# A change to a kernel

A Trainium2 kernel in raw Bass. Each change is traced through the code before it is run; then its result is given, and at the end why.

## The inputs

From the reference program:

~~~python
kernel_name = 'mk_decoder_postln_d1_seqx_r4_3c2bed'
~~~

The reference program's inputs, by name, type and shape:

~~~text
x: float32 [1, 2048, 256]
ctx_1024: float32 [1, 1601, 256]
L0_attn_W_in: float32 [256, 256]
L0_attn_b_in: float32 [256]
L0_attn_log_A: float32 [16, 16]
L0_attn_B_p: float32 [16, 16]
L0_attn_C_p: float32 [16, 16]
L0_attn_W_out: float32 [256, 256]
L0_attn_b_out: float32 [256]
L0_attn_gamma: float32 [256]
L0_attn_beta: float32 [256]
L0_xattn_Wq: float32 [256, 512]
L0_xattn_Wk: float32 [256, 512]
L0_xattn_Wv: float32 [256, 512]
L0_xattn_Wo: float32 [512, 256]
L0_xattn_bo: float32 [256]
L0_ffn_router_w: float32 [16, 256]
L0_ffn_gate_up_proj: float32 [16, 256, 512]
L0_ffn_down_proj: float32 [16, 256, 256]
L0_ffn_shared_gate_w: float32 [1024, 256]
L0_ffn_shared_up_w: float32 [1024, 256]
L0_ffn_shared_down_w: float32 [256, 1024]
~~~

## The kernel

This version passes the check below. Parts that the changes do not touch are left out, as marked.

~~~python
from contextlib import ExitStack
import concourse.bass as bass
from concourse import mybir
F32 = mybir.dt.float32
F32R = mybir.dt.float32r
I32 = mybir.dt.int32
ALU = mybir.AluOpType
ACT = mybir.ActivationFunctionType
AX = mybir.AxisListType
P = 128
S, D = 2048, 256
TILES = S // P
DK = D // P
# ... lines 14 to 21 left out
CHUNKS = S // QC
# ... lines 23 to 26 left out
def before_attention(nc, io, mem):
    K1, K2, V, ident = mem["K1"], mem["K2"], mem["V"], mem["ident"]
    with ExitStack() as ctx:
        def sb(name, shape, dt=F32):
            return ctx.enter_context(nc.sbuf_tensor(name, shape, dt))
        def sem(name):
            return ctx.enter_context(nc.semaphore(name))
        xT = sb("xT", [P, DK, S])
        z = xT[:, :, :].rearrange("p k (a n) -> p (k a) n", n=D)
        state = sb("state", [P, DK, S])
        xring = sb("xring", [P, 2, 4, D])
        w_in = sb("w_in", [P, DK, D])
        w_out = sb("w_out", [P, DK, D])
# ... lines 40 to 54 left out
        x1T, Q1, mxp, nm = mem["x1T"], mem["Q1"][0], mem["mxp"], mem["nm"]
# ... lines 56 to 106 left out
        def _(sp):
# ... lines 108 to 130 left out
            def store_x1b(g):
                sp.wait_ge(g_x1b, g + 1)
                sp.dma_start(io["x1b"].rearrange("(t p) n -> p t n", p=P)[:, 4 * g:4 * g + 4, :],
# ... lines 134 to 147 left out
        def _(pool):
# ... lines 149 to 158 left out
            def xb(g):
                pool.wait_ge(d_xring[g % 2], 16 * (g // 2 + 1))
                for t in range(4):
                    ins = pool.tensor_tensor(xring[:, g % 2, t], xring[:, g % 2, t], rows[:, 2, :], ALU.add)
                    ins.then_inc(g_xb, 1)
            def inverse(n, g, ready, done):
                pool.wait_ge(ready, 4 * (g + 1))
                link(pool.tensor_scalar(ve[:, n, 4 * g:4 * g + 4], mv[:, n, 4 * g:4 * g + 4, 1], EPS, None, ALU.add))
                pool.tensor_tensor(rstd[:, n, 4 * g:4 * g + 4], ve[:, n, 4 * g:4 * g + 4], mhalf[:], ALU.pow
                                   ).then_inc(done, 1)
            def x1b(g):
                pool.wait_ge(p_t, 4 * (g + 1))
                pool.wait_ge(a_x1, 4 * (g + 1))
                for t in range(4 * g, 4 * g + 4):
                    ins = pool.tensor_tensor(z[:, t, :], z[:, t, :], rows[:, 3, :], ALU.add)
                ins.then_inc(g_x1b, 1)
            def first(g):
                inverse(0, g, v_mv1, g_rstd1)
            def second(g):
                inverse(1, g, v_mv2, g_rstd2)
            for step, g in ((xb, 0), (xb, 1), (first, 0), (first, 1), (second, 0), (xb, 2), (first, 2), (second, 1),
                            (xb, 3), (first, 3), (x1b, 0), (second, 2), (x1b, 1), (second, 3), (x1b, 2), (x1b, 3)):
                step(g)
        @block.scalar
        def _(act):
# ... lines 184 to 202 left out
            def transposed(t):
                act.wait_ge(p_t, t + 1)
                if t < QT:
                    act.activation(x1T[:, :, t * P:(t + 1) * P], banks[t % 2][:, 0:D].rearrange("p (k n) -> p k n", k=DK),
# ... lines 207 to 210 left out
                act.activation(x1Tb[:, t % 2], banks[t % 2][:, 0:D].rearrange("p (k n) -> p k n", k=DK),
                               ACT.Copy).then_inc(a_t, 1)
                act.wait_ge(a_t, t + 1)
                act.dma_start(io["x1T"].rearrange("(k p) n -> p k n", p=P)[:, :, t * P:(t + 1) * P],
# ... lines 215 to 228 left out
        def _(dve):
# ... lines 230 to 236 left out
            dve.tensor_tensor(bB[:], cols[:, 0], cols[:, 2], ALU.mult).then_inc(prep, 1)
            dve.tensor_scalar(decay[:, 1], decay[:, 0], 1.0, None, ALU.add).then_inc(prep, 1)
# ... lines 239 to 241 left out
            for k in range(DK):
                dve.tensor_scalar(w_out[:, k], w_out[:, k], cols[:, 3, k:k + 1], None, ALU.mult).then_inc(prep, 1)
            dve.wait_ge(prep, 3)
            for n in range(8):
# ... lines 246 to 250 left out
                dve.tensor_tensor_scan(u, decay[:, 2, e:e + 1].to_broadcast([P, 512]), u,
                                       state[:, e, c * 512 - 1:c * 512] if c else 0.0,
                                       ALU.mult, ALU.add).then_inc(v_scan, 1)
# ... lines 254 to 260 left out
            def norm_a(t):
# ... lines 262 to 264 left out
                dve.tensor_tensor(z[:, t], banks[2 + t % 2][:, 0:D], rows[:, 0, :], ALU.add).then_inc(v_z, 1)
# ... lines 266 to 268 left out
            def norm_b(t):
# ... lines 270 to 272 left out
                link(dve.scalar_tensor_tensor(z[:, t], z[:, t], mv[:, 0, t, 0:1], rows[:, 1, :], ALU.subtract, ALU.mult))
                dve.scalar_tensor_tensor(z[:, t], z[:, t], rstd[:, 0, t:t + 1], xring[:, (t // 4) % 2, t % 4],
                                         ALU.mult, ALU.add).then_inc(v_b, 1)
# ... lines 276 to 278 left out
            def shifts(g):
                dve.wait_ge(g_rstd2, g + 1)
                tiles = slice(4 * g, 4 * g + 4)
                dve.scalar_tensor_tensor(shift[:, tiles], mv[:, 1, tiles, 0], -1.0, rstd[:, 1, tiles], ALU.mult, ALU.mult
# ... lines 283 to 298 left out
        def _(pe):
# ... lines 300 to 312 left out
            def out_proj(t):
# ... lines 314 to 316 left out
                for k in range(DK):
                    mm = pe.matmul(banks[2 + t % 2][:, 0:D], state[:, k, t * P:(t + 1) * P], w_out[:, k, :],
# ... lines 319 to 351 left out
            def query(_):
# ... lines 353 to 355 left out
                for k in range(DK):
                    mm = pe.matmul(banks[2][:], wq0[:, k, :], x1T[:, k, :], start=(k == 0), stop=(k == DK - 1))
# ... lines 358 to 379 left out
def attention(nc, io, mem):
    K1, K2, V, ident = mem["K1"], mem["K2"], mem["V"], mem["ident"]
    x1T, mxp, nm = mem["x1T"], mem["mxp"], mem["nm"]
    with ExitStack() as ctx:
        def sb(name, shape, dt=F32):
            return ctx.enter_context(nc.sbuf_tensor(name, shape, dt))
        def sem(name):
            return ctx.enter_context(nc.semaphore(name))
        wq = sb("wq", [P, DK, HID])
        wo = sb("wo", [P, PAIRS, D])
# ... lines 390 to 440 left out
        def _(sp):
            def queries(F, par, n):
                sp.wait_ge(a_hi, (F + 1) * 2)
                sp.sem_inc(s_free, 1)
                if n:
                    sp.wait_ge(p_qk, SEED + (F - 1) * KT)
                sp.sem_inc(s_free, 1)
                sp.dma_start(Q2[0:DH, par].bitcast(F32), Q1[par][0:DH].bitcast(F32)).then_inc(d_q2[par], 16)
            def maxima(F, par):
                sp.wait_ge(v_mT, F + 1)
                sp.sem_inc(s_free, 1)
# ... lines 452 to 454 left out
            def store(c):
                sp.wait_ge(v_x2, (c + 1) * QT)
                sp.sem_inc(s_free, 1)
                sp.dma_start(io["x2"].rearrange("(t p) n -> p t n", p=P)[:, bass.ds(c * QT, QT), :], x1[:]).then_inc(d_x2, 16)
                sp.sem_inc(s_free, 1)
            def chunk(c, first, last):
                for p in range(PAIRS):
                    F = c * PAIRS + (p + 1)
                    maxima(c * PAIRS + p, p % 2)
                    if not (last and p == PAIRS - 1):
                        queries(F, parity(p), True)
                    if p == PAIRS - 2 and not last:
                        sp.wait_ge(p_q, (c + 1) * PAIRS)
                        sp.sem_inc(s_free, 1)
                        sp.sem_inc(s_free, 1)
                        sp.dma_start(x1T[:], io["x1T"].rearrange("(k p) n -> p k n", p=P)[:, :, bass.ds((c + 1) * QC, QC)]
                                     ).then_inc(d_x1Tc, 16)
                    if p == 1 and not first:
                        store(c - 1)
                        sp.wait_ge(d_x2, c * 16)
                        sp.sem_inc(s_free, 1)
                        sp.dma_start(x1[:], io["x1b"].rearrange("(t p) n -> p t n", p=P)[:, bass.ds(c * QT, QT), :]
# ... lines 477 to 480 left out
            sp.dma_start(x1[:], io["x1b"].rearrange("(t p) n -> p t n", p=P)[:, 0:QT, :]).then_inc(d_x1c, 16)
            chunk(0, True, False)
            with sp.Fori(1, CHUNKS - 1) as c:
# ... lines 484 to 486 left out
        def _(pool):
            pool.sem_inc(g_add, G_ADDS)
# ... lines 489 to 494 left out
            def inverse(c):
                pool.wait_ge(v_mv3, (c + 1) * QT)
                pool.tensor_tensor(ve3[:], mv3[:, :, 1], eps3[:], ALU.add).then_inc(g_link3, 1)
                pool.wait_ge(g_link3, c + 1)
                pool.tensor_tensor(rstd3[:], ve3[:], mhalf3[:], ALU.pow).then_inc(g_rs3, 1)
                pool.wait_ge(g_rs3, c + 1)
            def chunk(c, first, last):
                for p in range(PAIRS):
                    shared = LAST_V if last and p == PAIRS - 1 else ()
                    for n, t in enumerate(t for t in range(2, KT) if t not in shared):
                        if p == 0 and t == KT - 1 and not first:
                            inverse(c - 1)
# ... lines 507 to 515 left out
                        pool.tensor_tensor(accG[0:r], so_far[0:r], probs[0:r, (p * KT + t) % RING], ALU.add).then_inc(g_add, 1)
            chunk(0, True, False)
            with pool.Fori(1, CHUNKS - 1) as c:
# ... lines 519 to 521 left out
        def _(act):
            act.sem_inc(a_probs, 2)
            act.sem_inc(a_av, SEED)
# ... lines 525 to 552 left out
            def chunk(c, first, last):
                for p in range(PAIRS):
                    ahead = not (last and p == PAIRS - 1)
# ... lines 556 to 565 left out
            act.sem_inc(a_hi, 2)
            chunk(0, True, False)
            with act.Fori(1, CHUNKS - 1) as c:
# ... lines 569 to 572 left out
        def _(dve):
            def q_low(F, par):
                for h in range(2):
                    dve.wait_ge(a_hi, F * 2 + (h + 1))
                    ins = dve.tensor_tensor(Q1[par][DH:P, h], mx[par][DH * h:DH * h + DH, :],
                                            Q1[par][0:DH, h].bitcast(F32), ALU.subtract).then_inc(v_lo, 1)
                dve.wait_ge(v_lo, F * 2 + 2)
                dve.sem_inc(v_mx, 1)
# ... lines 581 to 591 left out
            def max_row(F, par):
# ... lines 593 to 595 left out
                dve.sem_inc(v_misc, 1)
            def divide(c, p, i):
# ... lines 598 to 604 left out
                if i == QT - 1:
                    dve.sem_inc(v_misc, 1)
# ... lines 607 to 610 left out
                dve.tensor_tensor(oT[:, p, cols], o_raw[:, cols], rsum[:, cols], ALU.mult).then_inc(v_o, 1)
            def residual(c, i, bank):
# ... lines 613 to 615 left out
                dve.tensor_tensor(x1[:, i], bank[:, (i % 2) * D:(i % 2 + 1) * D], x1[:, i], ALU.add).then_inc(v_r, 1)
# ... lines 617 to 619 left out
                if i % 2:
                    dve.sem_inc(v_misc, 1)
                dve.bn_stats(st6[:, i], x1[:, i]).then_inc(v_link3, 1)
                dve.wait_ge(v_link3, c * QT + (i + 1))
                dve.sem_inc(v_stats, 1)
                dve.bn_aggr(mv3[:, i], st6[:, i]).then_inc(v_mv3, 1)
            def norm(c):
                dve.wait_ge(g_rs3, c + 1)
                for i in range(QT):
                    dve.tensor_scalar(x1[:, i], x1[:, i], mv3[:, i, 0:1], rstd3[:, i:i + 1], ALU.subtract, ALU.mult
                                      ).then_inc(v_x2, 1)
            def first_sum(c, p):
                dve.wait_ge(a_probs, (c * PAIRS + p) * KT + 4)
                dve.wait_ge(g_add, (c * PAIRS + p) * G_ADDS + 1)
                dve.tensor_tensor(accD[:], probs[:, (p * KT) % RING], probs[:, (p * KT + 1) % RING], ALU.add
                                  ).then_inc(v_add, 1)
            def chunk(c, first, last):
                for p in range(PAIRS):
                    ahead = not (last and p == PAIRS - 1)
                    F = c * PAIRS + (p + 1)
                    between = {1: lambda: first_sum(c, p)}
                    if p or not first:
                        before = (c, p - 1) if p else (c - 1, PAIRS - 1)
                        for i, n in enumerate(DIVIDE_AFTER):
                            between[n] = lambda i=i: divide(*before, i)
# ... lines 645 to 650 left out
                    if p == 0 and first:
                        dve.sem_inc(v_misc, 3)
# ... lines 653 to 655 left out
                    else:
                        for n in sorted(between):
                            between[n]()
                        for n, t in enumerate(LAST_V):
# ... lines 660 to 664 left out
                            else:
                                dve.wait_ge(v_add, CHUNKS * PAIRS + n)
                                dve.tensor_tensor(accL[0:r], accL[0:r], place, ALU.add).then_inc(v_add, 1)
            dve.sem_inc(v_o, SEED)
            dve.sem_inc(v_misc, SEED)
            dve.sem_inc(v_lo, 2)
            dve.sem_inc(v_mx, STEP_MX)
            dve.sem_inc(v_nm, 1)
            chunk(0, True, False)
            with dve.Fori(1, CHUNKS - 1) as c:
# ... lines 675 to 681 left out
        def _(pe):
            pe.sem_inc(p_pv, RING)
            for begun in (p_qk, p_sum, p_wo):
                pe.sem_inc(begun, SEED)
            pe.sem_inc(p_q, 1)
            pe.sem_inc(p_mx, STEP_MX - 1)
            def q_proj(pair, par):
                for k in range(DK):
                    mm = pe.matmul(mx[par][:], wq[:, k, pair * P:(pair + 1) * P], x1T[:, k, :],
# ... lines 691 to 730 left out
            def sums(c, p, use, shared=False):
# ... lines 732 to 740 left out
                for acc in parts:
                    for h in range(2):
                        mm = pe.matmul(misc[h * DH:(h + 1) * DH, :], ones[:], acc[:, h * QC:(h + 1) * QC],
                                       start=acc is parts[0], stop=acc is parts[-1])
                mm.then_inc(p_sum, 1)
            def output(c, a):
# ... lines 747 to 749 left out
                for i in (2 * a, 2 * a + 1):
                    for p in range(PAIRS):
                        mm = pe.matmul(misc[:, (i % 2) * D:(i % 2 + 1) * D], oT[:, p, i * P:(i + 1) * P], wo[:, p, :],
                                       start=(p == 0), stop=(p == PAIRS - 1))
                    mm.then_inc(p_wo, 1)
            def last_output(end):
# ... lines 756 to 759 left out
                for i in range(QT):
                    if end:
                        pe.wait_ge(v_o, SEED + (steps - 1) * QT + (i + 1))
                    for p in ((PAIRS - 1,) if end else range(PAIRS - 1)):
                        mm = pe.matmul(mx[i // 2][:, (i % 2) * D:(i % 2 + 1) * D], oT[:, p, i * P:(i + 1) * P], wo[:, p, :],
# ... lines 765 to 767 left out
            def chunk(c, first, last):
                for p in range(PAIRS):
                    ahead = not (last and p == PAIRS - 1)
                    F, pair, par = c * PAIRS + (p + 1), (p + 1) % PAIRS, parity(p)
                    before = (c, p - 1) if p else None if first else (c - 1, PAIRS - 1)
# ... lines 773 to 788 left out
                    if before:
                        values(*before, KT - 1)
                    scores_2(c, p, 0)
                    scores_2(c, p, 1)
                    if before:
                        sums(*before, sum_use(*before))
# ... lines 795 to 806 left out
            with pe.Fori(1, CHUNKS - 1) as c:
                chunk(c, False, False)
            chunk(CHUNKS - 1, False, True)
            values(CHUNKS - 1, PAIRS - 1, KT - 1)
            last_output(False)
            sums(CHUNKS - 1, PAIRS - 1, LAST_SUM_USE, shared=True)
            last_output(True)
EXPERTS, FE = 16, 256
# ... lines 815 to 821 stand in the diff
    with ExitStack() as ctx:
        def sb(name, shape, dt=F32):
# ... lines 824 to 830 stand in the diff
        wu = sb("wu", [P, DK, SF])
# ... lines 832 to 839 stand in the diff
        top = sb("top", [P, TILES])
        esc = sb("esc", [P, 3, TILES])
        work = sb("work", [P, 2, TILES, EXPERTS])
        oneh = sb("oneh", [P, TILES, EXPERTS])
        rev = sb("rev", [P, TILES])
        carry = sb("carry", [P, TILES + 1, EXPERTS])
        nt = sb("nt", [P, EXPERTS])
# ... lines 847 to 854 stand in the diff
        rsl = sb("rsl", [P, 2, QT])
        constl = sb("constl", [P, 2, QT])
        bt = [ctx.enter_context(nc.psum_tensor(f"bt{i}", [P, 512], F32)) for i in range(2)]
        bg = [ctx.enter_context(nc.psum_tensor(f"bg{i}", [P, 512], F32)) for i in range(2)]
        bu = [ctx.enter_context(nc.psum_tensor(f"bu{i}", [P, 512], F32)) for i in range(2)]
        br = ctx.enter_context(nc.psum_tensor("br", [P, 512], F32))
        bp = ctx.enter_context(nc.psum_tensor("bp", [P, 512], F32))
        d_x2i = [sem(f"d_x2i{c}") for c in range(CHUNKS - 1)]
        v_st, v_mvl, g_vel, g_rsl, v_last = sem("v_st"), sem("v_mvl"), sem("g_vel"), sem("g_rsl"), sem("v_last")
        d_gu = [sem(f"d_gu{i}") for i in range(2)]
        d_r, d_wd, d_zero, d_scatter = sem("d_r"), sem("d_wd"), sem("d_zero"), sem("d_scatter")
        g_zero = sem("g_zero")
        p_tr, a_tr, p_lg = sem("p_tr"), sem("a_tr"), sem("p_lg")
# ... lines 868 to 873 stand in the diff
        def _(sp):
            def load_x2(c):
                sp.dma_start(x2[:, c * QT:(c + 1) * QT], io["x2"].rearrange("(t p) n -> p t n", p=P)[:, c * QT:(c + 1) * QT, :]
                             ).then_inc(d_x2i[c], 16)
            load_x2(0)
            for i in range(2):
                half = slice(i * SF // 2, (i + 1) * SF // 2)
                sp.dma_start(wg[:, :, half], io["s_gateT"].rearrange("(k p) n -> p k n", p=P)[:, :, half]).then_inc(d_gu[i], 16)
                sp.dma_start(wu[:, :, half], io["s_upT"].rearrange("(k p) n -> p k n", p=P)[:, :, half]).then_inc(d_gu[i], 16)
                if i == 0:
                    load_x2(1)
                    sp.dma_start(wr[:], io["routerT"].rearrange("(k p) n -> p k n", p=P)).then_inc(d_r, 16)
                    load_x2(2)
            sp.dma_start(grid[:], io["grid"]).then_inc(d_r, 16)
# ... lines 888 to 895 stand in the diff
                             ).then_inc(mem["d_experts"], 16)
# ... lines 897 to 903 stand in the diff
            pool.memset(constl[:, 0], EPS).then_inc(g_vel, 1)
            pool.wait_ge(g_vel, 1)
            pool.memset(constl[:, 1], -0.5).then_inc(g_vel, 1)
            pool.wait_ge(g_vel, 2)
            pool.wait_ge(v_mvl, QT)
            pool.tensor_tensor(rsl[:, 0], mvl[:, :, 1], constl[:, 0], ALU.add).then_inc(g_vel, 1)
            pool.wait_ge(g_vel, 3)
            pool.tensor_tensor(rsl[:, 1], rsl[:, 0], constl[:, 1], ALU.pow).then_inc(g_rsl, 1)
            pool.memset(zero[:], 0.0).then_inc(g_zero, 1)
            pool.wait_ge(g_zero, 1)
            pool.memset(allone[:], 1.0).then_inc(g_zero, 1)
            pool.wait_ge(g_zero, 2)
            pool.memset(onesr[:], 1.0).then_inc(g_zero, 1)
            pool.wait_ge(g_zero, 3)
            pool.memset(carry[:, 0, :], 0.0).then_inc(g_zero, 1)
            pool.wait_ge(g_zero, 4)
# ... lines 920 to 928 stand in the diff
                                        x2s[:, t, :], None).then_inc(d_scatter, 16)
        @block.scalar
        def _(act):
            def copy_transposed(c):
                for t in range(c * QT, (c + 1) * QT):
                    act.wait_ge(p_tr, t + 1)
                    act.activation(x2T[:, :, t * P:(t + 1) * P], bt[t % 2][:, 0:D].rearrange("p (k n) -> p k n", k=DK),
                                   ACT.Copy).then_inc(a_tr, 1)
            def gates(c):
                for f in range(FK):
# ... lines 939 to 944 left out
                    if isinstance(c, int) and f == CHUNKS - 1:
                        act.wait_ge(v_route, 2)
                        act.activation(esc[:, 0], top[:], ACT.Exp, scale=-1.0).then_inc(a_sc, 1)
            copy_transposed(0)
            gates(0)
            with act.Fori(1, CHUNKS) as c:
                gates(c)
        @block.vector
        def _(dve):
            n_route = [0]
            def step(ins):
                n_route[0] += 1
                ins.then_inc(v_route, 1)
                dve.wait_ge(v_route, n_route[0])
            def by_tile(ap):
                return ap.unsqueeze(2).to_broadcast([P, TILES, EXPERTS])
            def by_expert(ap, n=TILES):
                return ap.unsqueeze(1).to_broadcast([P, n, EXPERTS])
# ... lines 963 to 968 stand in the diff
                step(dve.tensor_tensor(work[:, 1], work[:, 0], by_expert(grid[:, GRID_REV:GRID_REV + EXPERTS]), ALU.mult))
                step(dve.tensor_reduce(rev[:], work[:, 1], AX.X, ALU.max))
                dve.tensor_tensor(oneh[:], by_expert(grid[:, GRID_REV:GRID_REV + EXPERTS]), by_tile(rev[:]), ALU.is_equal
                                  ).then_inc(v_oh, 1)
                dve.wait_ge(a_sc, 1)
                dve.tensor_scalar(esc[:, 1], esc[:, 0], 1.0, None, ALU.add).then_inc(v_score, 1)
                dve.wait_ge(v_score, 1)
                dve.reciprocal(esc[:, 2], esc[:, 1]).then_inc(v_score, 1)
            def count():
                dve.wait_ge(p_px, 1)
                dve.wait_ge(g_zero, 4)
                for t in range(TILES):
                    step(dve.tensor_tensor(carry[:, t + 1], bp[:, 256 + t * EXPERTS:256 + (t + 1) * EXPERTS], carry[:, t],
                                           ALU.add))
            def place():
                counts = carry[:, TILES, :].unsqueeze(2).to_broadcast([P, EXPERTS, TILES])
                thresholds = grid[:, GRID_THR:GRID_THR + TILES].unsqueeze(1).to_broadcast([P, EXPERTS, TILES])
                step(dve.tensor_tensor(work[:, 0], counts, thresholds, ALU.is_gt))
                step(dve.tensor_reduce(nt[:], work[:, 0], AX.X, ALU.add))
                step(dve.tensor_tensor_scan(incl[:], onesr[:], nt[:], 0.0, ALU.mult, ALU.add))
                step(dve.tensor_tensor(off[:, 0], incl[:], nt[:], ALU.subtract))
                step(dve.tensor_scalar(off[:, 1], off[:, 0], float(P), None, ALU.mult))
                step(dve.tensor_tensor(work[:, 0], bp[:, 0:256].rearrange("p (t n) -> p t n", n=EXPERTS),
                                       carry[:, 0:TILES, :], ALU.add))
                step(dve.tensor_tensor(work[:, 1], work[:, 0], by_expert(off[:, 1]), ALU.add))
                step(dve.tensor_tensor(work[:, 0], work[:, 1], oneh[:], ALU.mult))
# ... lines 995 to 1002 stand in the diff
            def hidden(c, f):
                dve.wait_ge(a_silu, c * FK + (f + 1))
                dve.tensor_tensor(hT[:, f], silu[:, f % 2], bu[f % 2][:], ALU.mult).then_inc(v_h, 1)
            def residual(c):
                for i in range(QT):
                    dve.wait_ge(p_dn, c * QT + (i + 1))
                    t = c * QT + i
                    xx = x2[:, t] if isinstance(t, int) else x2[:, bass.ds(t, 1), :].squeeze(1)
                    dve.tensor_tensor(xx, bt[i % 2][:, 0:D], xx, ALU.add).then_inc(v_base, 1)
# ... lines 1012 to 1017 left out
            for i in range(QT):
                dve.tensor_scalar(x2[:, TILES - QT + i], mem["x1"][:, i], mvl[:, i, 0:1], rsl[:, 1, i:i + 1],
                                  ALU.subtract, ALU.mult).then_inc(v_last, 1)
# ... lines 1021 to 1026 left out
            dve.wait_ge(g_x2s, TILES)
            residual(0)
            with dve.Fori(1, CHUNKS) as c:
# ... lines 1030 to 1033 left out
        def _(pe):
            def logits(t):
                pe.wait_ge(a_tr, t + 1)
                for k in range(DK):
                    mm = pe.matmul(br[:, t * EXPERTS:(t + 1) * EXPERTS], x2T[:, k, t * P:(t + 1) * P], wr[:, k, :],
# ... lines 1039 to 1041 left out
            def transposes(c):
# ... lines 1043 to 1046 left out
                for t in range(c * QT, (c + 1) * QT):
                    if t >= 2:
                        pe.wait_ge(a_tr, t - 1)
                    for k in range(DK):
                        mm = pe.transpose(bt[t % 2][:, k * P:(k + 1) * P], x2[:, t, k * P:(k + 1) * P], ident[:])
                    mm.then_inc(p_tr, 1)
            def gate_up(c, f):
                cols = slice(c * 512, (c + 1) * 512) if isinstance(c, int) else bass.ds(c * 512, 512)
# ... lines 1055 to 1061 left out
            def down(c):
                pe.wait_ge(v_h, (c + 1) * FK)
                for i in range(QT):
                    if i >= 2 or not isinstance(c, int):
                        pe.wait_ge(v_base, c * QT + max(i - 1, 0))
                    for f in range(FK):
                        mm = pe.matmul(bt[i % 2][:, 0:D], hT[:, f, i * P:(i + 1) * P], wd[:, f, :],
                                       start=(f == 0), stop=(f == FK - 1))
                    mm.then_inc(p_dn, 1)
# ... lines 1071 to 1086 left out
                    pe.matmul(bp[:, 0:256], upper[:], oneh[:].rearrange("p t n -> p (t n)"), start=True, stop=True)
                    pe.matmul(bp[:, 256:512], allone[:], oneh[:].rearrange("p t n -> p (t n)"), start=True, stop=True
                              ).then_inc(p_px, 1)
            pe.wait_ge(d_wd, 16)
            down(0)
            with pe.Fori(1, CHUNKS) as c:
                for f in range(FK):
# ... lines 1094 to 1099 stand in the diff
    with ExitStack() as ctx:
        def sb(name, shape, dt=F32):
# ... lines 1102 to 1113 stand in the diff
        ve4 = sb("ve4", [P, TILES])
        rstd4 = sb("rstd4", [P, TILES])
        shift4 = sb("shift4", [P, TILES])
        mhalf4 = sb("mhalf4", [P, 4])
        eps4 = sb("eps4", [P, 4])
        bx = [ctx.enter_context(nc.psum_tensor(f"bx{i}", [P, 512], F32)) for i in range(2)]
        bgu = [ctx.enter_context(nc.psum_tensor(f"bgu{i}", [P, 512], F32)) for i in range(2)]
        bh = [ctx.enter_context(nc.psum_tensor(f"bh{i}", [P, 512], F32)) for i in range(2)]
        by = [ctx.enter_context(nc.psum_tensor(f"by{i}", [P, 512], F32)) for i in range(2)]
        d_xs = [sem(f"d_xs{i}") for i in range(UNROLL)]
        d_y = [sem(f"d_y{i}") for i in range(UNROLL)]
# ... lines 1125 to 1131 stand in the diff
        v_st4, a_out = sem("v_st4"), sem("a_out")
        block = ctx.enter_context(nc.Block())
        @block.sync
        def _(sp):
            xs_rows = io["sorted_x"].rearrange("(t p) n -> p t n", p=P)
            def load(j, r):
# ... lines 1138 to 1150 stand in the diff
                sp.dma_start(out_rows[:, 4 * g:4 * g + 4, :], base[:, 4 * g:4 * g + 4, :]).then_inc(d_out, 16)
            sp.wait_ge(d_out, 16 * TILES // 4)
        @block.gpsimd
        def _(pool):
            pool.memset(mhalf4[:], -0.5).then_inc(g_c4, 1)
# ... lines 1156 to 1186 stand in the diff
            def copy_x(j, r):
                act.wait_ge(p_x, j + 1)
                act.activation(xsT[:, r], bx[r % 2][:, 0:D], ACT.Copy).then_inc(a_x, 1)
            def gate(j, r):
                act.wait_ge(p_e, j + 1)
                act.activation(sil[:, r], bgu[r % 2][:, 0:FE], ACT.Silu).then_inc(a_s, 1)
# ... lines 1193 to 1203 stand in the diff
            for t in range(TILES):
                if t % 4 == 0:
                    act.wait_ge(v_shift, t // 4 + 1)
                act.activation(base[:, t], base[:, t], ACT.Identity, bias=shift4[:, t:t + 1], scale=rstd4[:, t:t + 1]
                               ).then_inc(a_out, 1)
        @block.vector
        def _(dve):
            def product(j, r):
                dve.wait_ge(a_s, j + 1)
                dve.tensor_tensor(h[:, r], sil[:, r], bgu[r % 2][:, FE:2 * FE], ALU.mult).then_inc(v_hh, 1)
            def copy_h(j, r):
                dve.wait_ge(p_h, j + 1)
                dve.tensor_copy(hTt[:, r], bh[r % 2][:, 0:FE]).then_inc(v_hT, 1)
            def copy_y(j, r, stored):
# ... lines 1218 to 1241 stand in the diff
                    dve.bn_stats(st7[:, t - 1], base[:, t - 1]).then_inc(v_st4, 1)
                if 2 <= t <= TILES + 1:
                    dve.wait_ge(v_st4, t - 1)
                    dve.bn_aggr(mv4[:, t - 2], st7[:, t - 2]).then_inc(v_mv4, 1)
                if t >= 9 and t % 4 == 1:
                    g = (t - 9) // 4
                    dve.wait_ge(g_r4, g + 1)
                    dve.scalar_tensor_tensor(shift4[:, 4 * g:4 * g + 4], mv4[:, 4 * g:4 * g + 4, 0], -1.0,
                                             rstd4[:, 4 * g:4 * g + 4], ALU.mult, ALU.mult).then_inc(v_shift, 1)
        @block.tensor
        def _(pe):
            def expert_of(j):
                return pe.value_load(te[0:1, bass.ds(j, 1)], min_val=0, max_val=EXPERTS - 1)
            def transpose_x(j, r, landed):
# ... lines 1256 to 1258 left out
                for k in range(DK):
                    mm = pe.transpose(bx[r % 2][:, k * P:(k + 1) * P], xs[:, r, k * P:(k + 1) * P], ident[:])
                mm.then_inc(p_x, 1)
            def gate_up(j, r, e):
                pe.wait_ge(a_x, j + 1)
                for k in range(DK):
                    mm = pe.matmul(bgu[r % 2][:], xsT[:, r, k * P:(k + 1) * P],
                                   w_gate_up[:, bass.ds(e * DK + k, 1), :].squeeze(1), start=(k == 0), stop=(k == DK - 1))
                mm.then_inc(p_e, 1)
            def transpose_h(j, r):
                pe.wait_ge(v_hh, j + 1)
                if not (isinstance(j, int) and j < 2):
                    pe.wait_ge(v_hT, j - 1)
                for k in range(DK):
                    mm = pe.transpose(bh[r % 2][:, k * P:(k + 1) * P], h[:, r, k * P:(k + 1) * P], ident[:])
                mm.then_inc(p_h, 1)
            def down(j, r):
                e = expert_of(j)
                pe.wait_ge(v_hT, j + 1)
                if not (isinstance(j, int) and j < 2):
                    pe.wait_ge(v_y, j - 1)
                for k in range(DK):
                    mm = pe.matmul(by[r % 2][:, 0:D], hTt[:, r, k * P:(k + 1) * P],
                                   w_down[:, bass.ds(e * DK + k, 1), :].squeeze(1), start=(k == 0), stop=(k == DK - 1))
                mm.then_inc(p_y, 1)
            def slot(j, n, i):
                r0, r1, r2 = n, (n + 1) % UNROLL, (n + 2) % UNROLL
                e = expert_of(j)
                if not (isinstance(j, int) and j == ETILES - 1):
                    transpose_x(j + 1, r2, (i + 1 + (n + 2) // UNROLL) * 16)
                transpose_h(j - 1, r0)
                gate_up(j, r1, e)
                down(j - 1, r0)
            transpose_x(0, 0, 16)
            transpose_x(1, 1, 16)
            pe.wait_ge(mem["d_experts"], 16 * 2 * EXPERTS // 4)
# ... lines 1295 to 1308 stand in the diff
        x1 = outer.enter_context(nc.sbuf_tensor("x1", [P, QT, D], F32))
        with ExitStack() as ctx:
            mem = {"ident": ident, "x1": x1}
            for name, shape, dt in (("K1", [P, HEADS, KEYS_PAD], F32R), ("K2", [P, HEADS, KEYS_PAD], F32R),
                                    ("V", [P, KT, HID], F32),
                                    ("x1T", [P, DK, QC], F32),
                                    ("mxp", [P, 2, TILE_U, len(KC)], F32),
                                    ("nm", [P, 2, TILE_U], F32)):
                mem[name] = ctx.enter_context(nc.sbuf_tensor(name, shape, dt))
            mem["Q1"] = [ctx.enter_context(nc.sbuf_tensor("Q1a", [P, 2, QC], F32R))]
            before_attention(nc, io, mem)
            if stages > 1:
                attention(nc, io, mem)
        if stages > 2:
            mem = {"ident": ident, "x1": x1, "d_experts": outer.enter_context(nc.semaphore("d_experts"))}
            for name, shape, dt in (("x2", [P, TILES, D], F32),
# ... lines 1325 to 1335 stand in the diff
           L0_ffn_shared_up_w, L0_ffn_shared_down_w):
    import numpy as np
    import concourse.bacc as bacc
    from concourse.bass_utils import run_bass_kernel_spmd
    ctx_rows = ctx_1024[0]
    host = {
        "x": x[0], "xT": x[0].T, "ctxT": np.concatenate([ctx_rows, ctx_rows[-1:]]).T,
        "w_inT": L0_attn_W_in.T, "w_outT": L0_attn_W_out.T,
        "cols": np.stack([np.reshape(a, (DK, P)) for a in (L0_attn_b_in, L0_attn_log_A, L0_attn_B_p, L0_attn_C_p)]
                         ).transpose(2, 0, 1),
        "b_out": L0_attn_b_out, "gamma": L0_attn_gamma, "beta": L0_attn_beta, "bo": L0_xattn_bo,
        "wq": L0_xattn_Wq, "wk": L0_xattn_Wk, "wv": L0_xattn_Wv, "wo": L0_xattn_Wo,
# ... lines 1348 to 1355 stand in the diff
    for name, a in host.items():
        a = np.ascontiguousarray(a)
        arrays["in_" + name] = a
        io[name] = nc.dram_tensor("in_" + name, a.shape, mybir.dt.from_np(a.dtype), kind="ExternalInput").ap()
    for name, shape in _SCRATCH.items():
        io[name] = nc.dram_tensor("scratch_" + name, shape, F32, kind="Internal").ap()
    io["out"] = nc.dram_tensor("out_0", (S, D), F32, kind="ExternalOutput").ap()
    program(nc, io)
    r = run_bass_kernel_spmd(nc, [arrays], core_ids=[0])
    return r.results[0]["out_0"].reshape(1, S, D)
~~~

## The check

Each version is built for the chip and then run in the instruction-level simulator with its race detector on. The run must end, and the outputs must be finite and agree with the reference within bounds. A version can fail by a data race, a semaphore race, a deadlock, NaN or inf, wrong values, a read of memory that it has not written, or a refusal by the build. The simulator fills memory that was never written with NaN and refuses most reads of bytes that still belong to an earlier tile. The race detector takes semaphore waits and drains, with what follows from them, as order. Queue order serves between TensorE's matmuls and transposes, except in the row-tile case below; on another engine it does not order a compute instruction's write after an earlier compute instruction's read, whatever the distance. It also counts as data races, when nothing orders them, two engines on one PSUM bank and 32-partition quadrant, reads included; two matmuls from different row tiles of one tiling mode into one bank and quadrant; and two Pool instructions in which different Q7 cores both read or both write the same 16 partitions, the cores being counted from each operand's start partition. A wait on an engine's compute instruction covers its earlier compute instructions. Most reads of SBUF or PSUM bytes last written under another tensor's name are refused, padding included.

## Change 1, to the kernel above

~~~diff
--- before.py
+++ after.py
@@ -815,7 +815,10 @@
 SF = 1024
 FK = SF // P
 ETILES = TILES + EXPERTS - 1
-GRID_REV, GRID_THR, GRID_J = 0, EXPERTS, EXPERTS + TILES
+GRID_REV, GRID_THR, GRID_J, GRID_ID = 0, EXPERTS, EXPERTS + TILES, EXPERTS + TILES + ETILES
+GRID = GRID_ID + TILES
+ROW = D + 1
+ZT = 4
 def route_and_share(nc, io, mem):
     x2, pos, te, ident = mem["x2"], mem["pos"], mem["te"], mem["ident"]
     w_gate_up, w_down = mem["w_gate_up"], mem["w_down"]
@@ -824,7 +827,7 @@
             return ctx.enter_context(nc.sbuf_tensor(name, shape, dt))
         def sem(name):
             return ctx.enter_context(nc.semaphore(name))
-        x2s = sb("x2s", [P, TILES, D])
+        x2s = sb("x2s", [P, TILES, ROW])
         x2T = sb("x2T", [P, DK, S])
         wr = sb("wr", [P, DK, EXPERTS])
         wg = sb("wg", [P, DK, SF])
@@ -832,8 +835,8 @@
         wd = sb("wd", [P, FK, D])
         upper = sb("upper", [P, P])
         allone = sb("allone", [P, P])
-        grid = sb("grid", [P, EXPERTS + TILES + 2 * TILES])
-        zero = sb("zero", [P, 4, D])
+        grid = sb("grid", [P, GRID])
+        zero = sb("zero", [P, ZT, ROW])
         silu = sb("silu", [P, 2, 512])
         hT = sb("hT", [P, FK, 512])
         lg = sb("lg", [P, TILES, EXPERTS])
@@ -847,8 +850,8 @@
         incl = sb("incl", [P, EXPERTS])
         off = sb("off", [P, 2, EXPERTS])
         posf = sb("posf", [P, TILES])
-        cmpj = sb("cmpj", [P, 2 * TILES, EXPERTS])
-        tef = sb("tef", [P, 2, 2 * TILES])
+        cmpj = sb("cmpj", [P, ETILES, EXPERTS])
+        tef = sb("tef", [P, 2, ETILES])
         onesr = sb("onesr", [P, EXPERTS])
         stl = sb("stl", [P, QT, 6])
         mvl = sb("mvl", [P, QT, 2])
@@ -868,6 +871,7 @@
         v_route = sem("v_route")
         a_sc, v_oh, p_px, v_pos, v_score, g_x2s = (sem("a_sc"), sem("v_oh"), sem("p_px"), sem("v_pos"),
                                                    sem("v_score"), sem("g_x2s"))
+        v_ids = sem("v_ids")
         p_gu, a_silu, v_h, p_dn, v_base = sem("p_gu"), sem("a_silu"), sem("v_h"), sem("p_dn"), sem("v_base")
         block = ctx.enter_context(nc.Block())
         @block.sync
@@ -888,8 +892,10 @@
             sp.dma_start(upper[:], io["upper"]).then_inc(d_r, 16)
             sp.dma_start(wd[:], io["s_downT"].rearrange("(k p) n -> p k n", p=P)).then_inc(d_wd, 16)
             sp.wait_ge(g_zero, 1)
-            for t in range(0, 2 * TILES, 4):
-                sp.dma_start(io["sorted_x"].rearrange("(t p) n -> p t n", p=P)[:, t:t + 4, :], zero[:]).then_inc(d_zero, 16)
+            for t in range(0, ETILES, ZT):
+                n = min(ZT, ETILES - t)
+                sp.dma_start(io["sorted_x"].rearrange("(t p) n -> p t n", p=P)[:, t:t + n, :], zero[:, 0:n]
+                             ).then_inc(d_zero, 16)
             for e in range(0, EXPERTS, 4):
                 sp.dma_start(w_gate_up[:, e * DK:(e + 4) * DK, :],
                              io["gate_up"].rearrange("e (k p) n -> p (e k) n", p=P)[:, e * DK:(e + 4) * DK, :]
@@ -897,7 +903,7 @@
                 sp.dma_start(w_down[:, e * DK:(e + 4) * DK, :],
                              io["down"].rearrange("e (k p) n -> p (e k) n", p=P)[:, e * DK:(e + 4) * DK, :]
                              ).then_inc(mem["d_experts"], 16)
-            sp.wait_ge(d_zero, 16 * 2 * TILES // 4)
+            sp.wait_ge(d_zero, 16 * ((ETILES + ZT - 1) // ZT))
             sp.wait_ge(d_scatter, 16 * TILES)
         @block.gpsimd
         def _(pool):
@@ -920,9 +926,10 @@
             pool.wait_ge(v_score, 2)
             pool.wait_ge(v_last, QT)
             for t in range(TILES):
-                pool.tensor_scalar(x2s[:, t], x2[:, t], esc[:, 2, t:t + 1], 0.0, ALU.mult, ALU.add).then_inc(g_x2s, 1)
+                pool.tensor_scalar(x2s[:, t, 0:D], x2[:, t], esc[:, 2, t:t + 1], 0.0, ALU.mult, ALU.add).then_inc(g_x2s, 1)
             pool.wait_ge(v_pos, 1)
-            pool.wait_ge(d_zero, 16 * 2 * TILES // 4)
+            pool.wait_ge(v_ids, 1)
+            pool.wait_ge(d_zero, 16 * ((ETILES + ZT - 1) // ZT))
             for t in range(TILES):
                 pool.wait_ge(g_x2s, t + 1)
                 pool.indirect_dma_start(io["sorted_x"][:, :], bass.IndirectOffsetOnAxis(pos[:, t:t + 1], 0),
@@ -963,6 +970,7 @@
             def choose():
                 dve.wait_ge(p_lg, 1)
                 dve.wait_ge(d_r, 48)
+                dve.tensor_copy(x2s[:, :, D], grid[:, GRID_ID:GRID_ID + TILES]).then_inc(v_ids, 1)
                 step(dve.tensor_copy(lg[:], br[:, 0:TILES * EXPERTS].rearrange("p (t n) -> p t n", n=EXPERTS)))
                 step(dve.tensor_reduce(top[:], lg[:], AX.X, ALU.max))
                 step(dve.tensor_tensor(work[:, 0], lg[:], by_tile(top[:]), ALU.is_equal))
@@ -995,8 +1003,8 @@
                 step(dve.tensor_reduce(posf[:], work[:, 0], AX.X, ALU.add))
                 dve.tensor_copy(pos[:], posf[:]).then_inc(v_pos, 1)
             def experts():
-                tiles = grid[:, GRID_J:GRID_J + 2 * TILES].unsqueeze(2).to_broadcast([P, 2 * TILES, EXPERTS])
-                step(dve.tensor_tensor(cmpj[:], by_expert(incl[:], 2 * TILES), tiles, ALU.is_le))
+                tiles = grid[:, GRID_J:GRID_J + ETILES].unsqueeze(2).to_broadcast([P, ETILES, EXPERTS])
+                step(dve.tensor_tensor(cmpj[:], by_expert(incl[:], ETILES), tiles, ALU.is_le))
                 step(dve.tensor_reduce(tef[:, 0], cmpj[:], AX.X, ALU.add))
                 step(dve.tensor_scalar(tef[:, 1], tef[:, 0], float(EXPERTS - 1), None, ALU.min))
                 step(dve.tensor_copy(te[:], tef[:, 1]))
@@ -1094,6 +1102,7 @@
                     gate_up(c, f)
                 down(c)
 UNROLL = 6
+TURNS = (ETILES - 1) // UNROLL
 def experts(nc, io, mem):
     base, pos, te, ident = mem["x2"], mem["pos"], mem["te"], mem["ident"]
     w_gate_up, w_down = mem["w_gate_up"], mem["w_down"]
@@ -1102,12 +1111,13 @@
             return ctx.enter_context(nc.sbuf_tensor(name, shape, dt))
         def sem(name):
             return ctx.enter_context(nc.semaphore(name))
-        xs = sb("xs", [P, UNROLL, D])
+        xs = sb("xs", [P, UNROLL, ROW])
         xsT = sb("xsT", [P, UNROLL, D])
         sil = sb("sil", [P, UNROLL, FE])
         h = sb("h", [P, UNROLL, FE])
         hTt = sb("hTt", [P, UNROLL, FE])
         ysb = sb("ysb", [P, UNROLL, D])
+        row = sb("row", [P, UNROLL], mybir.dt.uint32)
         yg = sb("yg", [P, TILES, D])
         st7 = sb("st7", [P, TILES, 6])
         mv4 = sb("mv4", [P, TILES, 2])
@@ -1125,7 +1135,7 @@
         d_yg = [sem(f"d_yg{i}") for i in range(4)]
         d_out = sem("d_out")
         g_c4 = sem("g_c4")
-        s_turn = sem("s_turn")
+        s_turn, v_row = sem("s_turn"), sem("v_row")
         p_x, a_x, p_e, a_s, v_hh, p_h, v_hT, p_y, v_y = (sem("p_x"), sem("a_x"), sem("p_e"), sem("a_s"), sem("v_hh"),
                                                          sem("p_h"), sem("v_hT"), sem("p_y"), sem("v_y"))
         v_f, v_mv4, g_l4, g_r4, v_shift = sem("v_f"), sem("v_mv4"), sem("g_l4"), sem("g_r4"), sem("v_shift")
@@ -1138,13 +1148,22 @@
                 sp.dma_start(xs[:, r], xs_rows[:, bass.ds(j, 1), :].squeeze(1)).then_inc(d_xs[r], 16)
             for r in range(UNROLL):
                 load(r, r)
-            with sp.Fori(0, (ETILES - 1) // UNROLL - 1) as i:
+            with sp.Fori(0, TURNS - 1) as i:
                 for r in range(UNROLL):
                     sp.wait_ge(p_x, i * UNROLL + (r + 1))
+                    sp.wait_ge(v_row, i * UNROLL + (r + 1))
                     sp.sem_inc(s_turn, 1)
                     load(i * UNROLL + (r + UNROLL), r)
-            sp.wait_ge(p_x, ETILES - UNROLL)
-            load(ETILES - 1, 0)
+            for j in range(TURNS * UNROLL, ETILES):
+                sp.wait_ge(p_x, j - UNROLL + 1)
+                sp.wait_ge(v_row, j - UNROLL + 1)
+                load(j, j % UNROLL)
+            for r in range(UNROLL):
+                sp.wait_ge(d_y[r], 16 * ((ETILES - 1 - r) // UNROLL + 1))
+            for g in range(TILES // 4):
+                sp.dma_start(yg[:, 4 * g:4 * g + 4, :],
+                             io["routed"][1:S + 1, :].rearrange("(t p) n -> p t n", p=P)[:, 4 * g:4 * g + 4, :]
+                             ).then_inc(d_yg[g], 16)
             out_rows = io["out"].rearrange("(t p) n -> p t n", p=P)
             for g in range(TILES // 4):
                 sp.wait_ge(a_out, 4 * (g + 1))
@@ -1156,31 +1175,28 @@
             pool.wait_ge(g_c4, 1)
             pool.memset(eps4[:], EPS).then_inc(g_c4, 1)
             pool.wait_ge(g_c4, 2)
-            y_rows = io["sorted_y"].rearrange("(t p) n -> p t n", p=P)
-            def store(j, r):
+            def store(j, r, turn):
                 pool.wait_ge(v_y, j + 1)
                 pool.sem_inc(g_c4, 1)
-                pool.dma_start(y_rows[:, bass.ds(j, 1), :].squeeze(1), ysb[:, r]).then_inc(d_y[r], 16)
-            with pool.Fori(0, (ETILES - 1) // UNROLL) as i:
+                if r or turn is not None:
+                    before = (r - 1) % UNROLL
+                    pool.wait_ge(d_y[before], 16 * ((0 if turn is None else turn) + (1 if r else 0)))
+                    pool.sem_inc(g_c4, 1)
+                pool.indirect_dma_start(io["routed"][:, :], bass.IndirectOffsetOnAxis(row[:, r:r + 1], 0),
+                                        ysb[:, r, :], None).then_inc(d_y[r], 16)
+            for r in range(UNROLL):
+                store(r, r, None)
+            with pool.Fori(1, TURNS) as i:
                 for r in range(UNROLL):
-                    store(i * UNROLL + r, r)
-            store(ETILES - 1, 0)
-            for r in range(UNROLL):
-                pool.wait_ge(d_y[r], 16 * ((ETILES - 1 - r) // UNROLL + 1))
-            def gather(g):
-                for t in range(4 * g, 4 * g + 4):
-                    pool.indirect_dma_start(yg[:, t, :], None, io["sorted_y"][:, :],
-                                            bass.IndirectOffsetOnAxis(pos[:, t:t + 1], 0)).then_inc(d_yg[g], 16)
+                    store(i * UNROLL + r, r, i)
+            for j in range(TURNS * UNROLL, ETILES):
+                store(j, j % UNROLL, j // UNROLL)
             def inverse(g):
                 pool.wait_ge(v_mv4, 4 * (g + 1))
                 pool.tensor_tensor(ve4[:, 4 * g:4 * g + 4], mv4[:, 4 * g:4 * g + 4, 1], eps4[:], ALU.add).then_inc(g_l4, 1)
                 pool.wait_ge(g_l4, g + 1)
                 pool.tensor_tensor(rstd4[:, 4 * g:4 * g + 4], ve4[:, 4 * g:4 * g + 4], mhalf4[:], ALU.pow).then_inc(g_r4, 1)
-            for g in range(3):
-                gather(g)
-            inverse(0)
-            gather(3)
-            for g in range(1, 4):
+            for g in range(4):
                 inverse(g)
         @block.scalar
         def _(act):
@@ -1193,11 +1209,11 @@
             copy_x(0, 0)
             copy_x(1, 1)
             gate(0, 0)
-            with act.Fori(0, (ETILES - 1) // UNROLL - 1) as i:
+            with act.Fori(0, TURNS - 1) as i:
                 for n in range(UNROLL):
                     copy_x(i * UNROLL + (n + 2), (2 + n) % UNROLL)
                     gate(i * UNROLL + (n + 1), (1 + n) % UNROLL)
-            for j in range(ETILES - UNROLL, ETILES):
+            for j in range((TURNS - 1) * UNROLL + 1, ETILES):
                 if j + 1 < ETILES:
                     copy_x(j + 1, (j + 1) % UNROLL)
                 gate(j, j % UNROLL)
@@ -1218,24 +1234,29 @@
                 dve.wait_ge(p_y, j + 1)
                 if stored is not None:
                     dve.wait_ge(d_y[r], stored)
+                dve.tensor_copy(row[:, r:r + 1], xs[:, r, D:D + 1]).then_inc(v_row, 1)
+                dve.wait_ge(v_row, j + 1)
                 dve.tensor_copy(ysb[:, r], by[r % 2][:, 0:D]).then_inc(v_y, 1)
             product(0, 0)
             for j in range(1, 1 + UNROLL):
                 copy_h(j - 1, (j - 1) % UNROLL)
                 product(j, j % UNROLL)
                 copy_y(j - 1, (j - 1) % UNROLL, None)
-            with dve.Fori(1, (ETILES - 1) // UNROLL) as i:
+            with dve.Fori(1, TURNS) as i:
                 for n in range(UNROLL):
                     j = i * UNROLL + (1 + n)
                     copy_h(j - 1, n)
                     product(j, (1 + n) % UNROLL)
                     copy_y(j - 1, n, i * 16)
-            copy_h(ETILES - 1, 0)
-            copy_y(ETILES - 1, 0, 16 * ((ETILES - 1) // UNROLL))
+            for j in range(TURNS * UNROLL + 1, ETILES + 1):
+                copy_h(j - 1, (j - 1) % UNROLL)
+                if j < ETILES:
+                    product(j, j % UNROLL)
+                copy_y(j - 1, (j - 1) % UNROLL, 16 * ((j - 1) // UNROLL))
             for t in range(TILES + 6):
                 if t < TILES:
                     if t % 4 == 0:
-                        dve.wait_ge(d_yg[t // 4], 64)
+                        dve.wait_ge(d_yg[t // 4], 16)
                     dve.tensor_tensor(base[:, t], base[:, t], yg[:, t], ALU.add).then_inc(v_f, 1)
                 if 1 <= t <= TILES:
                     dve.wait_ge(v_f, t)
@@ -1295,14 +1316,13 @@
             gate_up(0, 0, expert_of(0))
             for n in range(UNROLL):
                 slot(1 + n, n, 0)
-            with pe.Fori(1, (ETILES - 1) // UNROLL - 1) as i:
+            with pe.Fori(1, TURNS - 1) as i:
                 for n in range(UNROLL):
                     slot(i * UNROLL + (1 + n), n, i)
-            last = (ETILES - 1) // UNROLL - 1
-            for n in range(UNROLL):
-                slot(last * UNROLL + 1 + n, n, last)
-            transpose_h(ETILES - 1, 0)
-            down(ETILES - 1, 0)
+            for j in range((TURNS - 1) * UNROLL + 1, ETILES):
+                slot(j, (j - 1) % UNROLL, (j - 1) // UNROLL)
+            transpose_h(ETILES - 1, (ETILES - 1) % UNROLL)
+            down(ETILES - 1, (ETILES - 1) % UNROLL)
 def program(nc, io, stages=3):
     with ExitStack() as outer:
         ident = outer.enter_context(nc.sbuf_tensor("ident", [P, P], F32))
@@ -1325,11 +1345,11 @@
                                     ("w_gate_up", [P, EXPERTS * DK, 2 * FE], F32),
                                     ("w_down", [P, EXPERTS * DK, D], F32),
                                     ("pos", [P, TILES], mybir.dt.uint32),
-                                    ("te", [P, 2 * TILES], I32)):
+                                    ("te", [P, ETILES], I32)):
                 mem[name] = outer.enter_context(nc.sbuf_tensor(name, shape, dt))
             route_and_share(nc, io, mem)
             experts(nc, io, mem)
-_SCRATCH = {"x1b": (S, D), "x1T": (D, S), "x2": (S, D), "sorted_x": (2 * S, D), "sorted_y": (ETILES * P, D)}
+_SCRATCH = {"x1b": (S, D), "x1T": (D, S), "x2": (S, D), "sorted_x": (ETILES * P, ROW), "routed": (S + 1, D)}
 def kernel(x, ctx_1024, L0_attn_W_in, L0_attn_b_in, L0_attn_log_A, L0_attn_B_p, L0_attn_C_p, L0_attn_W_out,
            L0_attn_b_out, L0_attn_gamma, L0_attn_beta, L0_xattn_Wq, L0_xattn_Wk, L0_xattn_Wv, L0_xattn_Wo,
            L0_xattn_bo, L0_ffn_router_w, L0_ffn_gate_up_proj, L0_ffn_down_proj, L0_ffn_shared_gate_w,
@@ -1348,8 +1368,9 @@
         "routerT": L0_ffn_router_w.T, "gate_up": L0_ffn_gate_up_proj, "down": L0_ffn_down_proj,
         "s_gateT": L0_ffn_shared_gate_w.T, "s_upT": L0_ffn_shared_up_w.T, "s_downT": L0_ffn_shared_down_w.T,
         "ident": np.eye(P, dtype=np.float32), "upper": np.triu(np.ones((P, P), np.float32), 1),
-        "grid": np.tile(np.concatenate([EXPERTS - np.arange(EXPERTS), P * np.arange(TILES), np.arange(2 * TILES)]
+        "grid": np.concatenate([np.tile(np.concatenate([EXPERTS - np.arange(EXPERTS), P * np.arange(TILES), np.arange(ETILES)]
                                        ).astype(np.float32), (P, 1)),
+                                (1 + np.arange(P)[:, None] + P * np.arange(TILES)[None, :]).astype(np.float32)], 1),
     }
     nc = bacc.Bacc("TRN2", target_bir_lowering=False, num_devices=1)
     io, arrays = {}, {}
~~~

### Trace

1. Diff in order.
 - Constants: GRID_ID, GRID, ROW = 257, ZT = 4.
 - Route buffers: x2s and zero widen to ROW, grid becomes [P, GRID], cmpj and tef shrink to ETILES; new semaphore v_ids.
 - SP: zeroing loop over ETILES, d_zero total.
 - Pool: x2s[:, t, 0:D], waits v_ids and d_zero.
 - DVE: id copy into x2s[:, :, D]; experts() with ETILES.
 - experts(): xs to ROW, new row (uint32), v_row; SP loads also wait v_row; SP fetches yg from routed; Pool scatters ysb into routed; gathers removed.
 - ACT, DVE and PE tails rewritten with TURNS; te, scratch shapes and host grid changed.

2. Constants. TILES = 16, EXPERTS = 16, ETILES = 31, UNROLL = 6, TURNS = 30 // 6 = 5. GRID_ID = 16 + 16 + 31 = 63, GRID = 79. The host joins a (128, 63) tile with a (128, 16) array of 1 + p + 128t along axis 1, giving (128, 79), float32. It matches `grid`, whose load is whole.

3. Space in the route stage, bytes per partition. Kept: x2 16384, w_gate_up 65536, w_down 32768, x1 4096, ident 512, pos 64, te 124: 119484. Large ones: x2s 16448, x2T 16384, wg, wu, wd 24576, upper and allone 1024, zero 4112, silu 4096, hT 16384: 83024. Then lg 1024, work 2048, oneh 1024, carry 1088, cmpj 1984: 7168. Small: wr 128, grid 316, top 64, esc 192, rev 64, nt 64, incl 64, off 128, posf 64, tef 248, onesr 64, stl 96, mvl, rsl, constl 96: 1588. Total 211264. The Trainium skill gives about 208 KiB usable, so about 1,600 remain, enough for rounding a few odd sizes up. The experts stage drops x2T, hT and the shared weights, and gains 48 bytes.

4. Zeroing. t = 0, 4, ..., 28: eight DMAs, n = 4 seven times and min(4, 3) = 3 last. The waits are 16 * (34 // 4) = 128 = 8 * 16, a full total, so no partial count passes. All 31 * 128 rows of 257 are covered; zero[:] is memset whole and `sp.wait_ge(g_zero, 1)` precedes. Pool waits for d_zero before scattering, which orders write against write in sorted_x.

5. Who writes x2s[:, :, D]? `dve.tensor_copy(x2s[:, :, D], grid[:, GRID_ID:GRID_ID + TILES])` follows `dve.wait_ge(d_r, 48)`, that is wr, grid and upper landed. Shapes are [P, 16] each, float32. Pool writes only columns 0:D, so nothing overlaps. Scatters wait `v_ids` 1 and g_x2s t + 1. Does the extra DVE instruction shift v_route? It raises v_ids only, so ACT's `wait_ge(v_route, 2)` still means lg and top. Closed.

6. Expert list: cmpj [P, 31, 16], incl broadcast to n = 31, tiles from GRID_J 32..62, tef [P, 31], te [P, 31]. Indices read are at most 30.

7. DVE copy_y reads xs[:, r, D]. No direct wait on d_xs; is the DMA ordered? It waits p_y j + 1; down(j) on PE follows transpose_x(j), which takes a landed count for its slot. The order follows through PE. The load covers all 257 columns of xs[:, r].

8. Reload of xs. SP for tile j + 6 waits p_x and v_row j + 1: i = 0, r = 0 waits 1 and 1, loads 6; i = 3, r = 5 waits 24, loads 29; the tail j = 30 waits 25 and 25, loads slot 0. Can this cycle? transpose_x(j + 1) in slot(j) needs v_row of tile j - 5, whose down ran in slot(j - 4), earlier on PE. Its copy_y needs the store of tile j - 11, earlier still. No cycle.

9. row and ysb reuse. Tiles 0..5 pass `None`. In loop i, tile 6i + n waits d_y[n] >= 16i: i = 1, n = 0 waits 16, store 0 done; i = 4, n = 5 waits 64, tiles 5, 11, 17, 23 done. Tail j = 31: copy_h(30, 0), no product, copy_y(30, 0, 80), five uses done. Thus neither row nor ysb is overwritten beneath a DMA. The row copy converts whole numbers up to 2048, exact; v_y, following on the same engine and after a v_row wait, covers row for Pool.

10. Stores. Tile 0 has no predecessor; tile 1 waits d_y[0] 16; tile 6 (turn 1, r = 0) waits d_y[5] 16; tile 7 waits d_y[0] 32; tile 30 waits d_y[5] 80, with tiles 5, 11, 17, 23, 29 giving 80. So each scatter follows the completion of the preceding one. Two different DMAs hitting row 0 are therefore ordered. Each slot's semaphore has one DMA in flight, so full counts mean landed.

11. Does a padding row damage anything? Padding rows of sorted_x are zero, id 0, so they go to routed row 0. Several in one DMA repeat that index. The Trainium skill's DMA page says indices should be unique because only one writer's data lands. Here no sum is formed and SP reads `io["routed"][1:S + 1, :]`, so whichever row lands is never read. Token ids 1..2048 occur once each, hence rows 1..2048 are all written, by scatter through a shape of 2049 rows.

12. Fetch. SP waits d_y[0] 96 (tiles 0, 6, ..., 30) and d_y[1..5] 80 before reading routed. yg group g takes tokens p + 128t, matching the layout of base, and DVE waits d_yg[g] 16 for its single DMA. The removed block held Pool's total d_y waits; SP now has them. Pool's four inverse calls wait v_mv4 4, 8, 12, 16; DVE at t = 9 asks g_r4 1 after bn_aggr of tile 7, so no circle.

13. Tails. PE: loop j = 7..24, tail slots 25..30; j = 25 gives n = 0, i = 4, transposing 26 into slot 2, landed 80, its fifth use. j = 30 skips transposing. Then transpose_h and down on 30, slot 0. ACT: copies 2..25, then tail 25..30 copies 26..30; gates 1..24, then 25..30. DVE products reach 30 in the loop at i = 4, n = 5. All bank parities are unchanged because 6 is even.

14. Two register-valued waits in a row before SP's sem_inc: PE transpose_h and DVE copy_y already issue such pairs. g_c4 gains increments only after Pool's waits of 1 and 2, so no wait can be met by them.

15. Weighing: the riskiest access is the scatter into routed with repeated row 0. Across DMAs `pool.wait_ge(d_y[before], ...)` closes it; within one DMA the row is never read. A remaining doubt is whether repeats inside one instruction are counted. No fault stands on the printed lines, so the forecast is that the version will run and agree.

Verdict before the run: it passes the check (chance of passing: 83 in 100).

### Result

The version passed the check.

## Why change 1 passed

A near version failed with a data race:

~~~text
RaceCondition: Single-core race (core 0)
WRITE(scratch_routed) without proper synchronization with prior op WRITE(scratch_routed) that updates d_y1 to 16, but this WRITE only waited on d_y1 >= 0. Both are SDMA packets (numbered per (queue, engine) ring, over the whole run, in the order their producers registered them): prior is packets on SWDGE queue 0 (qPoolDynamic) engines 8,9,10,11,12,13,14,15 (#17 on engine 0); current is packets on SWDGE queue 0 (qPoolDynamic) engines 0,1,2,3,4,5,6,7,8,9,10,11,12,13,14,15 (#18 on engine 0): the two DMAs spray these bytes over their engines differently (or the simulator does not know which engine [cut]
[cut]
~~~

From that version to this one (the hunks that bear on the fault; 2 others are left out):

~~~diff
--- before.py
+++ after.py
@@ -1176,14 +1176,20 @@
             pool.memset(eps4[:], EPS).then_inc(g_c4, 1)
             pool.wait_ge(g_c4, 2)
-            def store(j, r):
+            def store(j, r, turn):
                 pool.wait_ge(v_y, j + 1)
                 pool.sem_inc(g_c4, 1)
+                if r or turn is not None:
+                    before = (r - 1) % UNROLL
+                    pool.wait_ge(d_y[before], 16 * ((0 if turn is None else turn) + (1 if r else 0)))
+                    pool.sem_inc(g_c4, 1)
                 pool.indirect_dma_start(io["routed"][:, :], bass.IndirectOffsetOnAxis(row[:, r:r + 1], 0),
                                         ysb[:, r, :], None).then_inc(d_y[r], 16)
-            with pool.Fori(0, TURNS) as i:
+            for r in range(UNROLL):
+                store(r, r, None)
+            with pool.Fori(1, TURNS) as i:
                 for r in range(UNROLL):
-                    store(i * UNROLL + r, r)
+                    store(i * UNROLL + r, r, i)
             for j in range(TURNS * UNROLL, ETILES):
-                store(j, j % UNROLL)
+                store(j, j % UNROLL, j // UNROLL)
             def inverse(g):
                 pool.wait_ge(v_mv4, 4 * (g + 1))
~~~

The new scatter is the easiest place to break. Padding rows of `sorted_x` come from `zero`, whose column D is 0, so every tile with padding sends rows to row 0 of `routed`, and two scatters can write the same DRAM bytes. The rule is the DMA page's: nothing orders DMAs across the 16 engines; a completion semaphore gives order.

`pool.wait_ge(d_y[before], 16 * ((0 if turn is None else turn) + (1 if r else 0)))` supplies it. Tile 1 waits d_y[0] at 16, tile 6 waits d_y[5] at 16, tile 7 waits d_y[0] at 32, and tile 30 waits d_y[5] at 80. Each value is the full count of all earlier scatters on that semaphore.

The near version's `store(j, r)` lacks this wait. Its message names a prior write to `scratch_routed` that brings d_y1 to 16, which is tile 1's scatter. The later write "only waited on d_y1 >= 0"; likely it is tile 2's scatter, meeting tile 1's at row 0.

The raced row is never used: `io["routed"][1:S + 1, :]` skips row 0, and rows 1 to 2048 each have one writer. On a chip the missing wait would likely leave the output unchanged (not run).

The trace in hindsight. The forecast was right. Step 10 decided it, with step 11: each scatter waits for the one before, and row 0 is never read. 

Step 7 rested on left-out lines: the wait inside `transpose_x` is not printed, only its `landed` argument. Step 14 rested partly on builder behaviour, reasoned from wait pairs that PE and DVE already issue.

The result settles three doubts: in the simulator, the repeats of row 0 inside one scatter, from all-zero padding rows, are accepted and the rewritten loop ends finish; in the build, the space fits within the about 1,600 bytes that step 3 left. It settles neither the repeats nor the loop ends for the chip.

To carry over. When stores become indirect scatters and filler rows, all zero as here, share a dump row, check that each scatter waits for the full completion count of the one before it, and that the dump row is never read.
